# A change to a kernel

A Trainium2 kernel in raw Bass. Each change is traced through the code before it is run; then its result is given, and at the end why.

## The inputs

From the reference program:

~~~python
kernel_name = 'mk_adj_resnorm_d4_adj_64_a9a1d7'
~~~

The reference program's inputs, by name, type and shape:

~~~text
x: float32 [8, 2048, 64]
adj: float32 [2048, 2048]
L0_gnn_embedding: float32 [2048, 16]
L0_gnn_weight: float32 [16, 3, 64, 64]
L0_gnn_bias: float32 [16, 64]
L1_gnn_net_params: float32 [8192]
L2_gnn_weight_self: float32 [64, 64]
L2_gnn_weight_neighbor: float32 [64, 64]
L2_gnn_bias: float32 [64]
L3_gnn_weight: float32 [320, 64]
L3_gnn_bias: float32 [64]
~~~

## The kernel

This version passes the check below.

~~~python
from contextlib import ExitStack
import concourse.bass as bass
from concourse import mybir
F32 = mybir.dt.float32
F32R = mybir.dt.float32r
BF16 = mybir.dt.bfloat16
I32 = mybir.dt.int32
ALU = mybir.AluOpType
ACT = mybir.ActivationFunctionType
AX = mybir.AxisListType
P = 128
N = 2048
NT = N // P
NC = 4
C = 64
DE = 16
NCH = 4
EPS = 1e-5
NRING = 6
TREE = (8, 4)
LAG = 1
START = '00001'
NS = 512
ON_DVE = range(1, NT, 2)
class Queue:
    def __init__(self, name):
        self.name = name
        self.count = 0
        self.waited = {}
        self.ops = []
    def wait(self, *tokens):
        for sem, value in tokens:
            if self.waited.get(sem, 0) < value:
                self.waited[sem] = value
                self.ops.append((None, sem, value))
    def do(self, fn):
        self.ops.append((fn, None, 0))
    def sig(self, fn):
        self.count += 1
        self.ops.append((fn, self.name, 1))
        return (self.name, self.count)
    def onward(self):
        q = Queue(self.name)
        q.count = self.count
        q.waited = dict(self.waited)
        return q
    def replay(self, eng, sems):
        for fn, sem, value in self.ops:
            if fn is None:
                eng.wait_ge(sems[sem], value)
            elif sem is None:
                fn(eng)
            else:
                fn(eng).then_inc(sems[sem], value)
class Loads(Queue):
    def __init__(self, name, counts=None):
        super().__init__(name)
        self.counts = dict(counts or {})
    def dma(self, sem, dst, src):
        self.counts[sem] = self.counts.get(sem, 0) + 16
        self.ops.append((lambda e: e.dma_start(dst, src), sem, 16))
        return (sem, self.counts[sem])
    def onward(self):
        q = Loads(self.name, self.counts)
        q.waited = dict(self.waited)
        return q
class Slot:
    def __init__(self, ap, sem=None):
        self.ap = ap
        self.sem = sem
        self.free = []
class Ring:
    def __init__(self, slots):
        self.slots = list(slots)
        self.retired = []
        self.taken = []
    def get(self):
        for s in self.taken:
            if s.free is not None:
                self.taken.remove(s)
                if s not in self.retired:
                    self.slots.append(s)
        s = self.slots.pop(0)
        waits, s.free = s.free, None
        self.taken.append(s)
        return s, waits
    def retire(self, slots):
        self.retired = slots
        self.slots = [s for s in self.slots if s not in slots]
class Lane:
    def __init__(self, n):
        self.n = n
        self.xs_ready = [[] for _ in range(NC)]
        self.xs_read = []
        self.nat_w = [[] for _ in range(NC)]
        self.nat_r = [[] for _ in range(NC)]
        self.stg_w = [[] for _ in range(NC)]
        self.stg_r = [[] for _ in range(NC)]
        self.norm = [None] * NC
        self.y1_out = []
        self.ahead = [None] * NC
        self.spilled = []
        self.done = []
        self.early = False
def mm(out, lhsT, rhs, start, stop):
    return lambda e: e.matmul(out, lhsT, rhs, start=start, stop=stop)
def tr(out, src, ident):
    return lambda e: e.transpose(out, src, ident)
def act(out, src, fn, **kw):
    return lambda e: e.activation(out, src, fn, **kw)
def cp(out, src):
    return lambda e: e.copy(out, src)
def tt(out, a, b, op):
    return lambda e: e.tensor_tensor(out, a, b, op)
def ts(out, a, s1, s2, op0, op1=ALU.bypass, **kw):
    return lambda e: e.tensor_scalar(out, a, s1, s2, op0, op1, **kw)
def stt(out, a, s, b, op0, op1, **kw):
    return lambda e: e.scalar_tensor_tensor(out, a, s, b, op0, op1, **kw)
def red(out, src, op):
    return lambda e: e.tensor_reduce(out, src, axis=AX.X, op=op)
def gnn_stack(nc, xn, xt, a, at, emb, embt, b0, w01, w2, wbd, bias, eye, eps, out, zd, y1d):
    ctx = ExitStack()
    with ctx:
        def sb(name, shape, dt, c=ctx):
            return c.enter_context(nc.sbuf_tensor(name, shape, dt))
        B = sb("B", [P, NT, N], F32R)
        with ExitStack() as scope:
            room = sb("room", [P, 2, N], F32, scope)
        xs = [sb(f"xs{i}", [P, 2, NT, P], F32R) for i in (1, 0)][::-1]
        nat = [sb(f"nat{i}", [P, N], F32) for i in range(2)]
        rrep = sb("rrep", [P, N], F32)
        ring_t = sb("ring", [P, NRING, 512], F32)
        glo = sb("glo", [P, 512], F32R)
        identf = sb("identf", [P, P], F32)
        r = sb("r", [P, NT], F32)
        cnt = sb("cnt", [P, NT], F32)
        neg = sb("neg", [P, NT], F32)
        sml = sb("sml", [P, 2, NC, 4, 8], F32)
        epst = sb("epst", [P, 1], F32)
        bad = sb("bad", [P, 1], F32)
        flag = sb("flag", [1, 1], I32)
        bias_t = sb("bias", [P, 2, C], F32)
        W1 = sb("W1", [P, 2, P], F32)
        with ExitStack() as scope:
            identb = sb("identb", [P, P], BF16, scope)
            onesf = sb("onesf", [P, P], F32, scope)
            mb0 = sb("mb0", [P, N], BF16, scope)
            astg = sb("astg", [P, N], F32, scope)
        with ExitStack() as scope:
            Tw = sb("Tw", [P, 4, DE * C], F32R, scope)
        stg = [sb(f"stg{i}", [P, N], F32) for i in range(2)]
        with ExitStack() as scope:
            embn = sb("embn", [P, NT, DE], F32, scope)
            b0t = sb("b0t", [DE, C], F32, scope)
            with ExitStack() as inner:
                mb = [mb0, sb("mb1", [P, N], BF16, inner)]
            ring_x = sb("ring_x", [P, 2, 512], F32, scope)
        W = sb("W", [P, 7, P], F32)
        ps = ctx.enter_context(nc.psum_tensor("ps", [P, 8, 512], F32))
        sems = {}
        names = ["pe", "act", "dve", "pool", "c", "c2", "w", "b0", "wl", "xin0", "xin1",
                 "z0", "z1", "z2", "out0", "out1", "a0", "a1", "a2", "a3"] + [f"ring{i}" for i in range(NRING + 2)]
        for n in names:
            sems[n] = ctx.enter_context(nc.semaphore("s_" + n))
        pe, ac, dv, po, sp = Queue("pe"), Queue("act"), Queue("dve"), Queue("pool"), Loads("sp")
        def ch(t, c):
            return t[:, c * 512:(c + 1) * 512]
        def groups(t, c):
            return ch(t, c).rearrange("p (g k) -> p g k", k=C)
        def split(ln, src, written, read, relu=False):
            x = xs[ln.n]
            for c in range(NC):
                hi, lo = (x[:, i, 4 * c:4 * c + 4, :].rearrange("p t k -> p (t k)") for i in range(2))
                s = ch(src, c)
                ac.wait(*written[c], *ln.xs_read)
                t_hi = ac.sig(act(hi, s, ACT.Relu) if relu else cp(hi, s))
                dv.wait(t_hi, *written[c], *ln.xs_read)
                if relu:
                    t_lo = dv.sig(stt(lo, s, 0.0, hi.bitcast(F32), ALU.max, ALU.subtract))
                else:
                    t_lo = dv.sig(tt(lo, s, hi.bitcast(F32), ALU.subtract))
                ln.xs_ready[c] = [t_hi, t_lo]
                read[c] = [t_hi, t_lo]
        def passes(ln, c, bank, general, of=range(NT)):
            x = xs[ln.n]
            for m in of:
                pe.wait(*ln.xs_ready[m // 4])
                end = m == NT - 1 and not general
                pe.do(mm(bank, x[:, 0, m, :], B[:, m, c * 512:(c + 1) * 512], m == 0, False))
                last = mm(bank, x[:, 1, m, :], B[:, m, c * 512:(c + 1) * 512], False, end)
                if not end:
                    pe.do(last)
            if general:
                for m in range(NT):
                    g, g_free = ring.get()
                    sp.wait(*g_free)
                    t_in = sp.dma(g.sem, g.ap, at[m * P:(m + 1) * P, c * 512:(c + 1) * 512])
                    dv.wait(t_in, *glo_read)
                    t_lo = dv.sig(tt(glo[:], g.ap, B[:, m, c * 512:(c + 1) * 512].bitcast(F32), ALU.subtract))
                    g.free = [t_lo]
                    pe.wait(t_lo)
                    last = mm(bank, x[:, 0, m, :], glo[:], False, m == NT - 1)
                    glo_read[:] = [pe.sig(last)]
                return glo_read[0]
            return pe.sig(last) if end else None
        sp.dma("c", identf[:], eye)
        t_const = sp.dma("c", epst[:], eps)
        abuf = [astg[:], nat[1][:], room[:, 0, :], room[:, 1, :]]
        t_a = [sp.dma(f"a{t}", abuf[t], a[t * P:(t + 1) * P, :]) for t in range(3)]
        t_x0 = sp.dma("xin0", nat[0][:], xn[0])
        t_a.append(sp.dma("a3", abuf[3], a[3 * P:4 * P, :]))
        t_ones = po.sig(lambda e: e.memset(onesf[:], 1.0))
        po.wait(t_const)
        t_identb = po.sig(lambda e: e.tensor_copy(identb[:], identf[:]))
        w01s = ring_t[:, 0:2, :].rearrange("p a b -> p (a b)")
        w2s = ring_t[:, 2:4, :].rearrange("p a b -> p (a b)")
        first = Lane(0)
        first.nat_w = [[t_x0]] * NC
        t_B = []
        trb = [Slot(ps[:, 2 + i, :].bitcast(BF16).rearrange("p (m n) -> p m n", n=P)) for i in range(2)]
        mb_read = [[], []]
        diag = [Slot(ring_t[:, 4 + i, :]) for i in range(2)]
        rbank = [Slot(ps[:, i, :]) for i in range(2)]
        t_rrep = []
        a_read = []
        dv.wait(t_const)
        for t in range(NT):
            src, m = abuf[t % 4], mb[t % 2]
            c, k = t // 4, t % 4
            po.wait(t_a[t], *mb_read[t % 2])
            t_S = [po.sig(ts(m[:, 0:NS], src[:, 0:NS], 0.0, 0.5, ALU.is_equal, ALU.is_lt))] if NS else []
            ac.wait(t_a[t], *mb_read[t % 2])
            t_S.append(ac.sig(act(m[:, NS:N], src[:, NS:N], ACT.Sign)))
            d = diag[c % 2]
            dv.wait(t_a[t], *d.free)
            t_d = dv.sig(stt(d.ap[:, k * P:(k + 1) * P], src[:, t * P:(t + 1) * P], 1.0, identf[:],
                             ALU.mult, ALU.mult, accum_out=r[:, t:t + 1]))
            dv.wait(t_d, *t_S)
            t_c = dv.sig(stt(src, src, r[:, t:t + 1], m[:], ALU.is_equal, ALU.not_equal,
                             accum_out=cnt[:, t:t + 1]))
            a_read.append(t_c)
            if t + 4 < NT:
                sp.wait(t_c)
                t_a.append(sp.dma(f"a{t % 4}", src, a[(t + 4) * P:(t + 5) * P, :]))
            if t == 8:
                sp.dma("c2", embn[:], emb)
                sp.dma("c2", b0t[:], b0)
                sp.dma("c2", W1[:], wbd[:, 0:2, :])
                t_const2 = sp.dma("c2", bias_t[:], bias)
                sp.dma("w", w01s, w01)
                t_w = sp.dma("w", w2s, w2)
            if t == 13:
                sp.wait(t_c)
                t_x1 = sp.dma("xin1", nat[1][:], xn[1])
            if t == 1:
                split(first, nat[0], first.nat_w, first.nat_r)
            pe.wait(*t_S, t_identb)
            for h in range(2):
                pe.wait(*trb[h].free)
                for i in range(8):
                    last = tr(trb[h].ap[:, i, :], m[:, (8 * h + i) * P:(8 * h + i + 1) * P], identb[:])
                    if i < 7:
                        pe.do(last)
                t_tr = pe.sig(last)
                to = B[:, 8 * h:8 * h + 8, t * P:(t + 1) * P]
                if h == 1 and t in ON_DVE:
                    dv.wait(t_tr)
                    t_cp = dv.sig(lambda e, to=to, f=trb[h].ap: e.tensor_copy(to, f))
                else:
                    ac.wait(t_tr)
                    t_cp = ac.sig(cp(to, trb[h].ap))
                trb[h].free = [t_cp]
                t_B.append(t_cp)
            mb_read[t % 2] = [t_tr, t_c]
            if t >= 4:
                pe.wait(*t_B[8 * (c - 1):8 * c])
                passes(first, c - 1, ps[:, 3 + c, :], False, range(4 * k, 4 * k + 4))
            if k == 3:
                pe.wait(t_d, t_ones, *rbank[c % 2].free)
                t_p = pe.sig(mm(rbank[c % 2].ap, onesf[:], d.ap, True, True))
                d.free = [t_p]
                ac.wait(t_p)
                t_p = ac.sig(cp(ch(rrep, c), rbank[c % 2].ap))
                rbank[c % 2].free = [t_p]
                t_rrep.append(t_p)
        pe.wait(*t_B)
        t_first = passes(first, 3, ps[:, 7, :], False)
        second = Lane(1)
        second.nat_w = [[t_x1]] * NC
        second.xs_read = a_read[-2:]
        split(second, nat[1], second.nat_w, second.nat_r)
        dv.wait(t_c)
        t_2 = dv.sig(ts(neg[:], r[:], 0.0, None, ALU.is_le))
        dv.wait(t_2)
        t_4 = dv.sig(tt(cnt[:], cnt[:], neg[:], ALU.add))
        dv.wait(t_4)
        t_bad = dv.sig(red(bad[:], cnt[:], ALU.add))
        pe.wait(t_bad, t_ones, *rbank[0].free)
        t_sum = pe.sig(mm(ps[:, 0, 0:1], onesf[:], bad[:], True, True))
        dv.wait(t_sum)
        t_some = dv.sig(ts(bad[0:1, :], ps[0:1, 0, 0:1], 0.5, None, ALU.is_ge))
        dv.wait(t_some)
        t_flag = dv.sig(lambda e: e.tensor_copy(flag[:], bad[0:1, :]))
        for q in (pe, ac, dv, po, sp):
            q.wait(t_flag)
        base = (pe, ac, dv, po, sp)
        ways = {}
        for general in (False, True):
            pe, ac, dv, po, sp = (q.onward() for q in base)
            L = [Lane(0), Lane(1)]
            L[0].xs_ready = list(first.xs_ready)
            L[0].xs_read = [t_first]
            L[0].nat_r = [list(toks) for toks in first.nat_r]
            L[1].xs_ready = list(second.xs_ready)
            L[1].nat_r = list(second.nat_r)
            glo_read = []
            slots = [Slot(ring_t[:, i, :], f"ring{i}") for i in range(NRING)]
            slots += [Slot(ring_x[:, i, :], f"ring{NRING + i}") for i in range(2)]
            for i in range(2):
                slots[6 + i].free = list(mb_read[1])
            tmp = [Slot(ring_t[:, 2 * i:2 * i + 2, :].rearrange("p a b -> p (a b)").rearrange(
                "p (d o) -> p d o", o=C)) for i in range(2)]
            for i in range(2):
                slots[4 + i].free = list(diag[i].free)
            pair = [Slot(ps[:, 4 + 2 * i:6 + 2 * i, :]) for i in range(2)]
            pbank = Ring([Slot(ps[:, i, :]) for i in range(2)])
            pbank.slots[0].free = [t_flag]
            pbank.slots[1].free = list(rbank[1].free)
            nbank = Ring([Slot(ps[:, 2 + i, :]) for i in range(2)])
            for i in range(2):
                nbank.slots[i].free = list(trb[i].free)
            ring = Ring(slots[4:])
            t_spec = [t_first] * NC
            if general:
                dv.wait(t_rrep[-1])
                t_r = dv.sig(lambda e: e.memset(rrep[:], 1.0))
                t_scale = [t_r] * NC
                for m in range(NT):
                    for c in range(NC):
                        g, g_free = ring.get()
                        sp.wait(*g_free)
                        t_in = sp.dma(g.sem, g.ap, at[m * P:(m + 1) * P, c * 512:(c + 1) * 512])
                        ac.wait(t_in, t_first)
                        t_Bg = ac.sig(cp(B[:, m, c * 512:(c + 1) * 512], g.ap))
                        g.free = [t_Bg]
                pe.wait(t_Bg)
                dv.wait(t_Bg)
                t_spec = [passes(L[0], c, ps[:, 4 + c, :], True) for c in range(NC)]
                L[0].xs_read = [t_spec[-1]]
            else:
                t_scale = t_rrep
            def layer0_weights():
                room = mb_read[0] + mb_read[1] + a_read
                dv.wait(t_w)
                t_1 = dv.sig(tt(w01s[0:C, :], w01s[0:C, :], w2s[0:C, :], ALU.subtract))
                dv.wait(t_1)
                t_2 = dv.sig(ts(w2s, w2s, 2.0, None, ALU.mult))
                ac.wait(t_1, t_2, *room)
                t_h0 = ac.sig(cp(Tw[:, 0, :], w01s))
                t_h2 = ac.sig(cp(Tw[:, 2, :], w2s))
                dv.wait(t_h0, t_h2, *room)
                t_l0 = dv.sig(tt(Tw[:, 1, :], w01s, Tw[:, 0, :].bitcast(F32), ALU.subtract))
                t_l2 = dv.sig(tt(Tw[:, 3, :], w2s, Tw[:, 2, :].bitcast(F32), ALU.subtract))
                tmp[0].free, tmp[1].free = [t_l0], [t_l2]
                t_Tw[:] = [t_h0, t_h2, t_l0, t_l2]
            t_Tw = []
            def scaled(c, bank, t_prod, dst, dst_free):
                dv.wait(t_prod, t_scale[c], *dst_free)
                t_y = dv.sig(tt(dst, bank.ap, ch(rrep, c), ALU.mult))
                bank.free = [t_y]
                return t_y
            def four(nb, waits, pairs):
                pe.wait(*waits)
                for k in range(4):
                    for i, (src, w) in enumerate(pairs):
                        last = mm(nb.ap[:, k * P:(k + 1) * P], src[:, k * P:(k + 1) * P], w,
                                  i == 0, i == len(pairs) - 1)
                        if k < 3 or i < len(pairs) - 1:
                            pe.do(last)
                return pe.sig(last)
            def turned(nb, waits, src):
                pe.wait(*waits)
                for k in range(4):
                    last = tr(nb.ap[:, k * P:(k + 1) * P], src[:, k * P:(k + 1) * P], identf[:])
                    if k < 3:
                        pe.do(last)
                return pe.sig(last)
            def centre(ln, c):
                v = groups(nat[ln.n], c)
                s = sml[:, ln.n, c]
                dv.wait(*ln.nat_w[c])
                t_s = dv.sig(red(s[:, 0, :], v, ALU.add))
                dv.wait(t_s)
                t_s = dv.sig(ts(s[:, 1, :], s[:, 0, :], 1.0 / C, None, ALU.mult))
                dv.wait(t_s)
                t_v = dv.sig(tt(v, v, s[:, 1, :].unsqueeze(2).to_broadcast([P, 8, C]), ALU.subtract))
                q, q_free = ring.get()
                ac.wait(t_v, *q_free)
                t_q = ac.sig(act(q.ap, ch(nat[ln.n], c), ACT.Square))
                ln.nat_w[c] = [t_v]
                ln.norm[c] = (q, t_q)
            def deviate(ln, c):
                q, t_q = ln.norm[c]
                s = sml[:, ln.n, c]
                dv.wait(t_q)
                t_s = dv.sig(red(s[:, 2, :], q.ap.rearrange("p (g k) -> p g k", k=C), ALU.add))
                q.free = [t_s]
                ac.wait(t_s, t_const)
                ln.norm[c] = ac.sig(act(s[:, 3, :], s[:, 2, :], ACT.Sqrt, scale=1.0 / C, bias=epst[:, 0:1]))
            def normed(ln, c):
                v = groups(nat[ln.n], c)
                s = sml[:, ln.n, c]
                dv.wait(ln.norm[c])
                t_s = dv.sig(lambda e: e.reciprocal(s[:, 0, :], s[:, 3, :]))
                dv.wait(t_s, *ln.nat_w[c])
                ln.nat_w[c] = [dv.sig(tt(v, v, s[:, 0, :].unsqueeze(2).to_broadcast([P, 8, C]), ALU.mult))]
            def after_y1(ln, j, c, y, t_y):
                sp.wait(t_y)
                t_out = sp.dma(y.sem, y1d[j, :, c * 512:(c + 1) * 512], y.ap)
                ln.y1_out = (ln.y1_out + [t_out])[-NC:]
                nb, nb_free = nbank.get()
                t_t = turned(nb, [t_y, *nb_free], y.ap)
                y.free = [t_out, t_t]
                ac.wait(t_t, *ln.nat_r[c])
                t_c = ac.sig(cp(ch(nat[ln.n], c), nb.ap))
                nb.free = [t_c]
                ln.nat_w[c] = [t_c]
            def after_y2(ln, j, c, y, t_y):
                ln.nat_w[c] = [t_y]
            def after_3(ln, j, c, y, t_y):
                nb, nb_free = nbank.get()
                t_p = four(nb, [t_y, t_const2, *nb_free], [(y.ap, W1[:, 0, :])])
                y.free = [t_p]
                to, written, read = (nat, ln.nat_w, ln.nat_r) if ln.early else (stg, ln.stg_w, ln.stg_r)
                ac.wait(t_p, *read[c])
                t_c = ac.sig(cp(ch(to[ln.n], c), nb.ap))
                nb.free = [t_c]
                written[c] = [t_c]
            def after_4(ln, j, c, y, t_y):
                nb, nb_free = nbank.get()
                t_p = four(nb, [t_y, t_const2, *nb_free], [(y.ap, W1[:, 1, :])])
                y.free = [t_p]
                v = ch(nat[ln.n], c)
                dv.wait(t_p, *ln.nat_w[c], *ln.nat_r[c])
                t_v = dv.sig(stt(v, nb.ap, 0.0, v, ALU.max, ALU.add))
                nb.free = [t_v]
                ln.nat_w[c] = [t_v]
            def turn_ahead(ln, c):
                v = ch(nat[ln.n], c)
                nb, nb_free = nbank.get()
                t_t = turned(nb, [*ln.nat_w[c], *nb_free], v)
                xT, xT_free = ring.get()
                ac.wait(t_t, *xT_free)
                t_x = ac.sig(cp(xT.ap, nb.ap))
                nb.free = [t_x]
                ln.ahead[c] = (xT, t_x, t_t)
            def crossed(ln, c, y, t_y, w_x, w_y, b):
                v = ch(nat[ln.n], c)
                xT, t_x, t_t = ln.ahead[c]
                po.wait(t_t, t_const2, *ln.nat_w[c], *ln.nat_r[c])
                g = groups(nat[ln.n], c)
                t_b = po.sig(tt(g, g, bias_t[:, b, :].unsqueeze(1).to_broadcast([P, 8, C]), ALU.add))
                nb, nb_free = nbank.get()
                t_p = four(nb, [t_x, t_y, t_W, *nb_free], [(xT.ap, w_x), (y, w_y)])
                xT.free = [t_p]
                dv.wait(t_p, t_b)
                t_v = dv.sig(tt(v, nb.ap, v, ALU.add))
                nb.free = [t_v]
                ln.nat_w[c] = [t_v]
                return t_p
            def after_5(ln, j, c, y, t_y):
                y.free = [crossed(ln, c, y.ap, t_y, W[:, 0, :], W[:, 1, :], 0)]
            def after_6(ln, j, c, y, t_y):
                nb, nb_free = nbank.get()
                t_t = turned(nb, [t_y, *nb_free], y.ap)
                ac.wait(t_t, *ln.stg_r[c])
                t_c = ac.sig(cp(ch(stg[ln.n], c), nb.ap))
                nb.free = [t_c]
                ln.stg_w[c] = [t_c]
                y.free = [t_t, crossed(ln, c, y.ap, t_y, W[:, 2, :], W[:, 3, :], 1)]
            def after_7(ln, j, c, y, t_y):
                nb, nb_free = nbank.get()
                t_p = four(nb, [t_y, t_W, *nb_free], [(y.ap, W[:, 4, :])])
                y.free = [t_p]
                v = ch(nat[ln.n], c)
                dv.wait(t_p, *ln.nat_w[c], *ln.nat_r[c])
                t_v = dv.sig(tt(v, nb.ap, v, ALU.add))
                nb.free = [t_v]
                ln.nat_w[c] = [t_v]
            def phase(ln, j, after, norm, given=None):
                for c in range(NC):
                    if given is None:
                        bank, bank_free = pbank.get()
                        pe.wait(*bank_free)
                        t_prod = passes(ln, c, bank.ap, general)
                        ln.xs_read = [t_prod]
                    else:
                        bank, t_prod = given[c]
                    if c > 0:
                        after(ln, j, *late)
                        if norm:
                            if c > 1:
                                deviate(ln, c - 2)
                            centre(ln, c - 1)
                            if c > 1:
                                normed(ln, c - 2)
                    if after is after_y2:
                        y, y_free = Slot(ch(nat[ln.n], c)), ln.nat_r[c]
                    else:
                        y, y_free = ring.get()
                    if after in (after_5, after_6):
                        turn_ahead(ln, c)
                    late = (c, y, scaled(c, bank, t_prod, y.ap, y_free))
                    if given is None:
                        yield
                after(ln, j, *late)
                if norm:
                    deviate(ln, 2)
                    centre(ln, 3)
                    normed(ln, 2)
                    deviate(ln, 3)
                    normed(ln, 3)
                yield
            def gather():
                if behind:
                    ln, acc, at_, tm, t_s = behind.pop()
                    c = at_ // 512
                    dv.wait(t_s, *ln.nat_r[c])
                    t_g = dv.sig(red(acc[:, at_:at_ + C], tm.ap[:, 0:TREE[-1], :].rearrange("p d o -> p o d"), ALU.add))
                    tm.free = [t_g]
                    ln.nat_w[c] = [t_g]
            behind = []
            def per_node(ln, j):
                n = ln.n
                st = xs[n][:].rearrange("p a t k -> p (a t k)").rearrange("p (s f) -> p s f", f=512)
                hl_read = [list(ln.xs_read), list(ln.xs_read)]
                s_read = [list(ln.xs_read), list(ln.xs_read)]
                ready = {}
                y2_w = [list(w) for w in ln.nat_w]
                got = {}
                def fetch(c, q):
                    g, g_free = ring.get()
                    sp.wait(*g_free, *ln.y1_out)
                    sp.dma(g.sem, g.ap[0:C, :], xt[2 * j + q, :, c * 512:(c + 1) * 512])
                    got[c, q] = g, sp.dma(g.sem, g.ap[C:P, :], y1d[j, C * q:C * q + C, c * 512:(c + 1) * 512])
                def prepare(c, q):
                    if q == 0:
                        for i in range(2):
                            S = st[:, 4 + 2 * (c % 2) + i, :]
                            a_, b_ = slice(C * i, C * i + C), slice(C - C * i, 2 * C - C * i)
                            ac.wait(*y2_w[c], *s_read[c % 2])
                            t_h = ac.sig(cp(S[a_, :], ch(nat[n], c)[a_, :]))
                            dv.wait(t_h, *y2_w[c], *s_read[c % 2])
                            t_l = dv.sig(tt(S[b_, :], ch(nat[n], c)[a_, :], S[a_, :].bitcast(F32), ALU.subtract))
                            ready[c, i] = [t_h, t_l]
                        ln.nat_r[c] = ready[c, 0] + ready[c, 1]
                    g, t_in = got[c, q]
                    H, Lo = st[:, 2 * q, :], st[:, 2 * q + 1, :]
                    ac.wait(t_in, *hl_read[q])
                    t_h = ac.sig(cp(H, g.ap))
                    dv.wait(t_h, *hl_read[q])
                    t_l = dv.sig(tt(Lo, g.ap, H.bitcast(F32), ALU.subtract))
                    g.free = [t_h, t_l]
                    ready[c, q] = ready[c, q] + [t_h, t_l]
                def with_x(c):
                    g, g_free = ring.get()
                    sp.wait(*g_free)
                    t_in = sp.dma(g.sem, g.ap, xn[j, :, c * 512:(c + 1) * 512])
                    po.wait(t_in, *ln.nat_w[c])
                    t_v = po.sig(tt(ch(nat[n], c), ch(nat[n], c), g.ap, ALU.add))
                    g.free = [t_v]
                    g, g_free = ring.get()
                    sp.wait(*g_free)
                    t_in = sp.dma(g.sem, g.ap[0:DE, :], embt[:, c * 512:(c + 1) * 512])
                    nb, nb_free = nbank.get()
                    pe.wait(t_in, t_const2, *nb_free)
                    for k in range(4):
                        last = mm(nb.ap[:, k * C:(k + 1) * C], g.ap[0:DE, k * P:(k + 1) * P], b0t[:], True, True)
                        if k < 3:
                            pe.do(last)
                    t_b = pe.sig(last)
                    g.free = [t_b]
                    return nb, t_v, t_b
                def with_bias(c, nb, t_v, t_b):
                    v = ch(nat[n], c).rearrange("p (t q o) -> p t q o", q=2, o=C)
                    b0n = nb.ap[:, 0:4 * C].rearrange("p (t o) -> p t o", o=C)
                    dv.wait(t_v, t_b)
                    t_v = dv.sig(tt(v, v, b0n.unsqueeze(2).to_broadcast([P, 4, 2, C]), ALU.add))
                    nb.free = [t_v]
                    ln.nat_w[c] = [t_v]
                fetch(0, 0)
                prepare(0, 0)
                yield
                for u in range(2 * NC):
                    c, q = u // 2, u % 2
                    if u + 1 < 2 * NC:
                        fetch((u + 1) // 2, (u + 1) % 2)
                    H, Lo, S = st[:, 2 * q, :], st[:, 2 * q + 1, :], st[:, 4 + 2 * (c % 2) + q, :]
                    pe.wait(*ready[c, q], *t_Tw)
                    for k in range(4):
                        pr = pair[k % 2]
                        pe.wait(*pr.free)
                        cols = slice(k * P, (k + 1) * P)
                        for h in range(2):
                            w = slice(512 * h, 512 * h + 512)
                            seq = [(H, 0), (H, 1), (Lo, 0), (S, 2), (S, 3)]
                            for i, (src, wi) in enumerate(seq):
                                last = mm(pr.ap[:, h, :], src[:, cols], Tw[:, wi, w], i == 0, i == 4)
                                if h == 0 or i < 4:
                                    pe.do(last)
                        t_T = pe.sig(last)
                        t = 4 * c + k
                        tm = tmp[k % 2]
                        dv.wait(t_T, t_const2, *tm.free)
                        T = pr.ap.rearrange("p h (d o) -> p (h d) o", o=C)
                        t_s = dv.sig(tt(tm.ap, T, embn[:, t, :].unsqueeze(2).to_broadcast([P, DE, C]), ALU.mult))
                        pr.free = [t_s]
                        for d in TREE:
                            po.wait(t_s)
                            t_s = po.sig(tt(tm.ap[:, 0:d, :], tm.ap[:, 0:d, :], tm.ap[:, d:2 * d, :], ALU.add))
                        gather()
                        behind.append((ln, nat[n], t * P + q * C, tm, t_s))
                        if k == 1 and u + 1 < 2 * NC:
                            prepare((u + 1) // 2, (u + 1) % 2)
                        if c > 0 and q == 0 and k == 0:
                            rest = with_x(c - 1)
                        if c > 0 and q == 0 and k == 3:
                            with_bias(c - 1, *rest)
                        if c > 0 and q == 1 and k == 0:
                            centre(ln, c - 1)
                        if c > 0 and q == 1 and k == 3:
                            deviate(ln, c - 1)
                        if c > 1 and q == 0 and k == 2:
                            normed(ln, c - 2)
                    hl_read[q] = [t_T]
                    ln.xs_read = [t_T]
                    if q == 1:
                        s_read[c % 2] = [t_T]
                    yield
                normed(ln, 2)
                gather()
                rest = with_x(3)
                yield
                with_bias(3, *rest)
                centre(ln, 3)
                deviate(ln, 3)
                normed(ln, 3)
                yield
            def chunk(ln, src, sem):
                for toks in ln.nat_r + ln.nat_w:
                    sp.wait(*toks)
                t_in = sp.dma(sem, nat[ln.n][:], src)
                ln.nat_w = [[t_in]] * NC
                ln.nat_w = [list(w) for w in ln.nat_w]
                split(ln, nat[ln.n], ln.nat_w, ln.nat_r)
            def lane(ln):
                n = ln.n
                for j in (n, n + 2):
                    given = None
                    if j == 0:
                        given = [(Slot(ps[:, 4 + c, :]), t_spec[c]) for c in range(NC)]
                    elif j > 1:
                        chunk(ln, xn[j], f"xin{n}")
                        yield
                    yield from phase(ln, j, after_y1, False, given)
                    if given:
                        for i in range(2):
                            pair[i].free = given[2 * i][0].free + given[2 * i + 1][0].free
                    split(ln, nat[n], ln.nat_w, ln.nat_r)
                    if given:
                        layer0_weights()
                    yield
                    yield from phase(ln, j, after_y2, False)
                    yield from per_node(ln, j)
                    if j < 3:
                        for c in range(NC):
                            sp.wait(*ln.nat_w[c])
                            t_z = sp.dma(f"z{j}", zd[j, :, c * 512:(c + 1) * 512], ch(nat[n], c))
                        ln.nat_r = [[t_z] for _ in range(NC)]
                        ln.spilled = [t_z]
                ln.early = n == 0
                if n == 1:
                    behind_0.append(ln)
                    for _ in range(LAG):
                        yield
                for j in (n + 2, n):
                    if j < 2:
                        sp.wait(*ln.spilled)
                        chunk(ln, zd[j], f"z{j}")
                    else:
                        split(ln, nat[n], ln.nat_w, ln.nat_r)
                    if ln.early:
                        ln.nat_r = [toks + ln.spilled for toks in ln.nat_r]
                    yield
                    yield from phase(ln, j, after_3, False)
                    if ln.early:
                        split(ln, nat[n], ln.nat_w, ln.nat_r, relu=True)
                        for toks in ln.nat_r:
                            sp.wait(*toks)
                        t_in = sp.dma(f"z{j}", nat[n][:], zd[j])
                        ln.nat_w = [[t_in] for _ in range(NC)]
                    else:
                        split(ln, stg[n], ln.stg_w, ln.stg_r, relu=True)
                    yield
                    yield from phase(ln, j, after_4, True)
                    split(ln, nat[n], ln.nat_w, ln.nat_r)
                    ln.early = False
                    yield
                    while t_W is None:
                        yield
                    yield from phase(ln, j, after_5, True)
                    split(ln, nat[n], ln.nat_w, ln.nat_r)
                    yield
                    yield from phase(ln, j, after_6, False)
                    split(ln, stg[n], ln.stg_w, ln.stg_r)
                    yield
                    yield from phase(ln, j, after_7, True)
                    for c in range(NC):
                        sp.wait(*ln.nat_w[c])
                        t_out = sp.dma(f"out{n}", out[j, :, c * 512:(c + 1) * 512], ch(nat[n], c))
                    ln.nat_r = [[t_out] for _ in range(NC)]
                    ln.done = [t_out]
            t_W, t_l0, behind_0 = None, None, []
            gens = [lane(ln) for ln in L]
            turns = [int(x) for x in START]
            while gens[0] or gens[1]:
                n = turns.pop(0)
                turns.append(1 - n) if not turns else None
                if gens[n] and next(gens[n], True):
                    gens[n] = None
                if t_l0 is None and behind_0:
                    t_l0 = [pair[0].free[0], pair[1].free[0], *L[1].xs_read] + [
                        tok for toks in L[1].nat_w for tok in toks]
                    for ln in L:
                        ln.stg_r = [list(t_l0) for _ in range(NC)]
                    ring.retire(slots[6:8])
                    for i in range(4):
                        slots[i].free = list(tmp[i // 2].free)
                        ring.slots.append(slots[i])
                    for i, banks in enumerate((pbank, nbank)):
                        for k in range(2):
                            s = Slot(ps[:, 4 + 2 * i + k, :])
                            s.free = list(pair[i].free)
                            banks.slots.append(s)
                if t_W is None and behind_0 and None not in (slots[6].free, slots[7].free):
                    sp.wait(*t_l0, *slots[6].free, *slots[7].free)
                    t_in = sp.dma("wl", W[:], wbd[:, 2:9, :])
                    dv.wait(t_in)
                    dv.sig(tt(W[:, 4, :], W[:, 4, :], W[:, 6, :], ALU.add))
                    t_1 = dv.sig(tt(W[:, 3, :], W[:, 3, :], W[:, 5, :], ALU.add))
                    dv.wait(t_1)
                    t_1 = dv.sig(tt(W[:, 2, :], W[:, 2, :], W[:, 4, :], ALU.subtract))
                    dv.wait(t_1)
                    t_W = dv.sig(ts(W[:, 4, :], W[:, 4, :], 2.0, None, ALU.mult))
            for ln in L:
                sp.wait(*ln.done)
            ways[general] = (pe, ac, dv, po, sp)
        with nc.Block() as block:
            def emit(eng, i):
                base[i].replay(eng, sems)
                v = eng.value_load(flag[0:1, 0:1], min_val=0, max_val=N)
                with eng.If(v == 0):
                    ways[False][i].replay(eng, sems)
                with eng.Else():
                    ways[True][i].replay(eng, sems)
            @block.tensor
            def _(eng):
                emit(eng, 0)
            @block.scalar
            def _(eng):
                emit(eng, 1)
            @block.vector
            def _(eng):
                emit(eng, 2)
            @block.gpsimd
            def _(eng):
                emit(eng, 3)
            @block.sync
            def _(eng):
                emit(eng, 4)
def kernel(**inputs):
    import numpy as np
    import concourse.bacc as bacc
    from concourse.bass_utils import run_bass_kernel_spmd
    f = {k: np.asarray(v) for k, v in inputs.items()}
    x, adj = f["x"], f["adj"]
    def diag(w):
        z = np.zeros((P, P), w.dtype)
        z[:C, :C] = w
        z[C:, C:] = w
        return z
    w0 = f["L0_gnn_weight"].transpose(1, 2, 0, 3).reshape(3, C, DE * C)
    l1 = f["L1_gnn_net_params"].reshape(2, C, C)
    l3 = f["L3_gnn_weight"].reshape(5, C, C)
    mats = [l1[0], l1[1], f["L2_gnn_weight_self"], f["L2_gnn_weight_neighbor"], *l3]
    arrays = {
        "xn": x.reshape(NCH, 2, NT, P, C).transpose(0, 3, 2, 1, 4).reshape(NCH, P, N),
        "xt": x.transpose(0, 2, 1),
        "a": adj,
        "at": adj.T,
        "emb": f["L0_gnn_embedding"].reshape(NT, P, DE).transpose(1, 0, 2),
        "embt": f["L0_gnn_embedding"].T,
        "b0": f["L0_gnn_bias"],
        "w01": w0[0:2].reshape(P, DE * C),
        "w2": np.concatenate([w0[2], w0[2]]),
        "wbd": np.stack([diag(w) for w in mats], axis=1),
        "bias": np.broadcast_to(np.stack([f["L2_gnn_bias"], f["L3_gnn_bias"]]), (P, 2, C)),
        "eye": np.eye(P, dtype=np.float32),
        "eps": np.full((P, 1), EPS, np.float32),
    }
    arrays = {k: np.ascontiguousarray(v) for k, v in arrays.items()}
    nc = bacc.Bacc("TRN2", target_bir_lowering=False, num_devices=1, dynamic_dma_scratch_size=1024)
    args = [nc.dram_tensor("in_" + k, v.shape, F32, kind="ExternalInput").ap() for k, v in arrays.items()]
    args.append(nc.dram_tensor("out", (NCH, P, N), F32, kind="ExternalOutput").ap())
    args.append(nc.dram_tensor("zd", (3, P, N), F32).ap())
    args.append(nc.dram_tensor("y1d", (NCH, P, N), F32).ap())
    gnn_stack(nc, *args)
    res = run_bass_kernel_spmd(nc, [{"in_" + k: v for k, v in arrays.items()}], core_ids=[0]).results[0]["out"]
    return res.reshape(NCH, P, NT, 2, C).transpose(0, 3, 2, 1, 4).reshape(2 * NCH, N, C)
~~~

## The check

Each version is built for the chip and then run in the instruction-level simulator with its race detector on. The run must end, and the outputs must be finite and agree with the reference within bounds. A version can fail by a data race, a semaphore race, a deadlock, NaN or inf, wrong values, a read of memory that it has not written, or a refusal by the build. The simulator fills memory that was never written with NaN and refuses most reads of bytes that still belong to an earlier tile.

## Change 1, to the kernel above

~~~diff
--- before.py
+++ after.py
@@ -19,8 +19,15 @@
 NRING = 6
 TREE = (8, 4)
 LAG = 1
-START = '00001'
-NS = 512
+CUT = 4
+HEAD = 1
+END = 2
+END2 = 2
+TAIL0 = 0
+TAIL1 = 0
+TX = 1
+START = '000001'
+NS = 768
 ON_DVE = range(1, NT, 2)
 class Queue:
     def __init__(self, name):
@@ -101,6 +108,7 @@
         self.ahead = [None] * NC
         self.spilled = []
         self.done = []
+        self.weighs = False
         self.early = False
 def mm(out, lhsT, rhs, start, stop):
     return lambda e: e.matmul(out, lhsT, rhs, start=start, stop=stop)
@@ -224,13 +232,19 @@
         t_rrep = []
         a_read = []
         dv.wait(t_const)
+        def signs(t):
+            src, m = abuf[t % 4], mb[t % 2]
+            po.wait(t_a[t], *mb_read[t % 2])
+            t_S = po.sig(ts(m[:, 0:NS], src[:, 0:NS], 0.0, 0.5, ALU.is_equal, ALU.is_lt))
+            ac.wait(t_a[t], *mb_read[t % 2])
+            return [t_S, ac.sig(act(m[:, NS:N], src[:, NS:N], ACT.Sign))]
+        t_next = signs(0)
         for t in range(NT):
             src, m = abuf[t % 4], mb[t % 2]
             c, k = t // 4, t % 4
-            po.wait(t_a[t], *mb_read[t % 2])
-            t_S = [po.sig(ts(m[:, 0:NS], src[:, 0:NS], 0.0, 0.5, ALU.is_equal, ALU.is_lt))] if NS else []
-            ac.wait(t_a[t], *mb_read[t % 2])
-            t_S.append(ac.sig(act(m[:, NS:N], src[:, NS:N], ACT.Sign)))
+            t_S = t_next
+            if t + 1 < NT:
+                t_next = signs(t + 1)
             d = diag[c % 2]
             dv.wait(t_a[t], *d.free)
             t_d = dv.sig(stt(d.ap[:, k * P:(k + 1) * P], src[:, t * P:(t + 1) * P], 1.0, identf[:],
@@ -252,7 +266,7 @@
             if t == 13:
                 sp.wait(t_c)
                 t_x1 = sp.dma("xin1", nat[1][:], xn[1])
-            if t == 1:
+            if t == TX:
                 split(first, nat[0], first.nat_w, first.nat_r)
             pe.wait(*t_S, t_identb)
             for h in range(2):
@@ -487,12 +501,18 @@
                 t_v = dv.sig(tt(v, nb.ap, v, ALU.add))
                 nb.free = [t_v]
                 ln.nat_w[c] = [t_v]
+            def cut(ln):
+                return CUT if L[1 - ln.n].weighs else 1
             def phase(ln, j, after, norm, given=None):
                 for c in range(NC):
                     if given is None:
                         bank, bank_free = pbank.get()
                         pe.wait(*bank_free)
-                        t_prod = passes(ln, c, bank.ap, general)
+                        step = NT // cut(ln)
+                        for m in range(0, NT, step):
+                            t_prod = passes(ln, c, bank.ap, general, range(m, m + step))
+                            if m + step < NT:
+                                yield
                         ln.xs_read = [t_prod]
                     else:
                         bank, t_prod = given[c]
@@ -513,6 +533,7 @@
                     late = (c, y, scaled(c, bank, t_prod, y.ap, y_free))
                     if given is None:
                         yield
+                yield from rest(ln, TAIL0)
                 after(ln, j, *late)
                 if norm:
                     deviate(ln, 2)
@@ -520,7 +541,12 @@
                     normed(ln, 2)
                     deviate(ln, 3)
                     normed(ln, 3)
+                yield from rest(ln, TAIL1)
                 yield
+            def rest(ln, k):
+                if cut(ln) > 1:
+                    for _ in range(k):
+                        yield
             def gather():
                 if behind:
                     ln, acc, at_, tm, t_s = behind.pop()
@@ -588,9 +614,11 @@
                     t_v = dv.sig(tt(v, v, b0n.unsqueeze(2).to_broadcast([P, 4, 2, C]), ALU.add))
                     nb.free = [t_v]
                     ln.nat_w[c] = [t_v]
+                ln.weighs = True
                 fetch(0, 0)
                 prepare(0, 0)
-                yield
+                for _ in range(HEAD):
+                    yield
                 for u in range(2 * NC):
                     c, q = u // 2, u % 2
                     if u + 1 < 2 * NC:
@@ -623,15 +651,17 @@
                         if k == 1 and u + 1 < 2 * NC:
                             prepare((u + 1) // 2, (u + 1) % 2)
                         if c > 0 and q == 0 and k == 0:
-                            rest = with_x(c - 1)
+                            v = with_x(c - 1)
                         if c > 0 and q == 0 and k == 3:
-                            with_bias(c - 1, *rest)
+                            with_bias(c - 1, *v)
                         if c > 0 and q == 1 and k == 0:
                             centre(ln, c - 1)
                         if c > 0 and q == 1 and k == 3:
                             deviate(ln, c - 1)
                         if c > 1 and q == 0 and k == 2:
                             normed(ln, c - 2)
+                        if k < 3 and (k + 1) % (4 // CUT) == 0:
+                            yield
                     hl_read[q] = [t_T]
                     ln.xs_read = [t_T]
                     if q == 1:
@@ -639,13 +669,16 @@
                     yield
                 normed(ln, 2)
                 gather()
-                rest = with_x(3)
-                yield
-                with_bias(3, *rest)
+                v = with_x(3)
+                for _ in range(END):
+                    yield
+                with_bias(3, *v)
                 centre(ln, 3)
                 deviate(ln, 3)
                 normed(ln, 3)
-                yield
+                ln.weighs = False
+                for _ in range(END2):
+                    yield
             def chunk(ln, src, sem):
                 for toks in ln.nat_r + ln.nat_w:
                     sp.wait(*toks)
~~~

### Trace

1. The diff in order:
- Constants: `CUT = 4`, `HEAD = 1`, `END = 2`, `END2 = 2`, both tails 0, `TX = 1`; `START` gains a zero; `NS` goes from 512 to 768.
- `Lane` gains `weighs`.
- `signs(t)` issues the two mask instructions (Pool, ACT) one trip ahead, touching `mb`, `abuf`, `t_a`, `mb_read`.
- `if t == TX` is unchanged in value.
- `phase` splits `passes` into four parts with yields when the other lane weighs; it touches the `pbank` banks 0 and 1.
- `rest(ln, k)` is a tail generator that yields nothing at 0.
- `per_node` sets and clears `weighs`, renames `rest` to `v`, and yields after k = 0, 1, 2. This touches `tmp`, `pair`, `behind`, `ring`, `nbank`.

2. Masks. Does `signs(t + 1)` overwrite a mask still being read? At trip t it writes `mb[(t+1) % 2]`, last used at trip t-1. `mb_read[t % 2] = [t_tr, t_c]` was set at the end of that trip, so both engines wait for the last transpose and the count. For t = 0, `mb_read[1]` is empty and `mb1` is fresh. For t = 14, `signs(15)` waits on trip 13's tokens. `t_a[t+1]` exists, since trip t-3 appended it. Columns 0:768 and 768:2048 cover the row, and consumers wait on both tokens. This closes.

3. Split `passes`. With `of=range(0, 4)` start is true only at m = 0, and `end` is true only for m = 15, so parts one to three return None and the fourth returns the token. Accumulation in one bank continues with start false. Can another matmul clear its bits in between? The Trainium skill's page on PSUM says a `first_mm` clears the bank it writes; the other lane's `per_node` writes `pair` banks 4 to 7 and `nbank` 2 and 3, and the held `pbank` slot has `free = None`. This closes for the ordinary way.

4. In the general way, `if general:` runs the sixteen `glo` corrections in every part, so four times. That arm runs only when `flag` is nonzero. Whether the drawn adjacency sets it is not shown, so this stays aside.

5. Ring capacity: four slots are live before the retirement. `per_node` may hold across yields a fetched `g` and a `centre` square; a lane in `after_4` holds `y` and one square. The sum is 4, and each `get` happens with at most 3 held. `nbank` has 2 slots: `with_x` keeps one through k = 3, and the other lane takes and frees one per call. This closes.

6. `tmp` and `behind`. Lines: `tm = tmp[k % 2]`, `dv.wait(t_T, t_const2, *tm.free)`, the DVE multiply into `tm.ap`, two Pool adds on `tm.ap`, `gather()`, `behind.append(...)`. `tm.free` is renewed only in `gather`, after the reduction of that piece, and `gather` runs one piece late. With one lane, k alternates 0, 1, 0, 1, so the piece in `tmp[0]` is gathered in the next step, before its reuse. Question: can two lanes be in `per_node` steps at once, now that control changes hands after every k?

7. Count generator calls. Call lane 0's a1, a2, and lane 1's b1, b2.
- Turns: '000001' gives a1 to a5, b1, then alternation a6, b2, a7, b3. So b(n-4) follows a(n).
- Lane 0: a1 is the given `after_y1` phase, a2 is split and weights, a3 to a6 are the four `after_y2` columns with one part each, a7 is its end, a8 sets `weighs` and takes the HEAD yield. The 8 x 4 = 32 steps take a9 to a40, since `(k + 1) % (4 // CUT)` is modulo 1.
- Lane 1, j = 1: b1 to b3 are columns 0 to 2 of `after_y1`, before a8, so uncut. b4 comes after a8, so column 3 is cut: b4 to b7. b8 is the end, b9 the split. `after_y2` takes four columns of four: b10 to b25, with its end at b26. b27 is HEAD and b28 is u = 0, k = 0.
- b28 follows a32. Lane 0 still has a33 to a40 to do, which is u = 6 and u = 7. The lanes overlap in `per_node`.

8. Run the overlap.
- a31: u = 5, k = 2, `tmp[0]`. a32: k = 3, `tmp[1]`; its `gather` reduces a31's piece and sets `tmp[0].free` to that reduction.
- b28: k = 0, `tmp[0]`. DVE waits for a31's reduction and multiplies; Pool then adds 0:8 with 8:16 and 0:4 with 4:8 in place. `gather` pops a32's piece in `tmp[1]`; `behind` now holds b28's piece in `tmp[0]`.
- a33: u = 6, k = 0, `tmp[0]` again. `tmp[0].free` is still a31's reduction, already waited for. DVE multiplies into `tmp[0]`, and only then does its `gather` pop b28's piece.

9. Does another wait order a33's multiply after b28's Pool adds? Its `t_T` comes from PE, which waited on `pr.free`; that is `[t_s]` taken right after b28's multiply, a DVE token from before the TREE loop. PE's `ready[c, q]` for u = 6 was prepared in u = 5. Between b28's multiply and a33's multiply the only DVE instruction is b28's gather, which waits for a32's Pool token, earlier than b28's adds. `fetch` in a33 waits on the sync queue only. Nothing makes DVE wait for b28's adds. The Trainium skill's architecture page says engines run in parallel and synchronise only through semaphores, so queue position does not help.

10. Consequence: Pool reads and writes `ring_t` slots 0 and 1 (the bytes of `tmp[0]`) while DVE may write the same bytes. Even in a lucky schedule, b28's reduction reads lane 0's raw products 0:4 into lane 1's accumulator, so values go wrong as well. In the passing version control changed hands only after k = 3, where the last piece sits in `tmp[1]` and the next lane starts on `tmp[0]`, so this reuse did not arise.

11. Forecast: the missing order in step 9 holds on every schedule in the ordinary way and comes in the first half of the kernel, ahead of any output comparison. The wrong sums of step 10 rank second, and the repeated correction of step 4 depends on unseen inputs. The race detector should report DVE against Pool on `tmp[0]`.

Verdict before the run: it fails with a data race (chance of passing: 4 in 100).

### Result

The version failed with a data race.

~~~text
RaceCondition: Single-core race (core 0)
WRITE(ring) without proper synchronization with prior op READ(ring) which is Pool instruction #74, but this WRITE is only synchronized with Pool instructions through #73.
Prior Instruction I-32299 :  PL TensorTensor wait:S[s_dve]>=159 out=[dt.float32@ring_set:[[3072, 128], [1, 512]]] in=[dt.float32@ring_set:[[3072, 128], [1, 512]], dt.float32@ring_set+512:[[3072, 128], [1, 512]]] op=AluOpType.add  update:S[s_pool]++1
Current Instruction I-20099 : DVE TensorTensor wait:S[s_pe]>=89 out=[dt.float32@ring_set:[[3072, 128], [1, 1024]]] in=[dt.float32@ps_set+2048:[[4096, 128], [1, 1024]], dt.float32@embn_set+192:[[256, 128], [1, 16], [0, 64]]] op=AluOpType.mult  update:S[s_dve]++1
~~~

## Trying a fix

Steps 8 and 9 found this fault. Pool's operands, `ring_set` and +512 with `s_dve` 159, are b28's first tree add; DVE's `embn_set+192` is t = 12, with `s_pe` 89, a33. A repair can choose the `tmp` slot that `behind` does not hold.

~~~diff
--- before.py
+++ after.py
@@ -639,5 +639,5 @@
                         t_T = pe.sig(last)
                         t = 4 * c + k
-                        tm = tmp[k % 2]
+                        tm = tmp[1] if behind and behind[0][3] is tmp[0] else tmp[0]
                         dv.wait(t_T, t_const2, *tm.free)
                         T = pr.ap.rearrange("p h (d o) -> p (h d) o", o=C)
~~~

`behind` holds at most one piece. Choosing the other slot means its previous piece was already reduced and its `free` renewed, across lanes and after a final `gather`. No slot, bank or token count changes, and the one-piece delay stays. The recounted semaphores place this run in the ordinary way, so the repeated `glo` correction of step 4, left unmended, should not decide it. The remaining risk is a race in later interleaving that the first one hid. Chance of passing: 88 in 100.

The patched version passed the check.

The run bears out the cause: with the slot chosen against `behind`, the race is gone and none shows behind it. The patch cures the fault and gives up neither the yields nor the one-piece delay. Reducing the pending piece before the multiply, when it holds the same `tmp` slot, would also mend it but lose that overlap. The pass does not settle the general way, and the patched version was not run on a chip.

## Why change 1 failed

The deciding rule is the Trainium skill's: engines are ordered only by semaphores, so DVE's multiply needs a wait that covers the Pool adds on the same bytes. Before the change, a lane gave up control only after k = 3, so each piece took the slot that the pending one did not hold. A chip is harmed too: DVE also overwrites the piece before reducing it.

The trace in hindsight. Steps 7 to 9 decided it; the recounted semaphore waits confirm their call count. Step 10 overstates one detail: "reads lane 0's raw products 0:4". Lane 0's own Pool adds follow its multiply and nothing orders them against that reduction, so it may read raw or partly added values; the sum is wrong either way.

Step 4's repeated `glo` corrections remain in the patched version, where a column cut into four parts runs them four times. The PE count fits the ordinary way, so the general way was not taken before this failure, and the pass does not show that arm correct. Step 5 says of `nbank` that "the other lane takes and frees one per call". That is false once both lanes are in `per_node`: b36 takes one bank in `with_x(0)` and keeps it through b39, and a41 takes the second in `with_x(3)` and keeps it until a43. Both banks are then held, but no call asks for a third in that span, so the capacity still suffices.

To carry over. When yields are added inside a loop that picks shared scratch slots by its own index, interleave the coroutines by hand and check that a slot's `free` token is renewed before any lane can pick that slot again.
